# A change to a kernel

A Trainium2 kernel in raw Bass for eight cores. Each change is traced through the code before it is run; then its result is given, and at the end why.

## The inputs

From the reference program:

~~~python
kernel_name = 'mk_hybrid_d1_jaxref_1024_71bbf6'
~~~

The reference program's inputs, by name, type and shape, before any split over the cores:

~~~text
L0_attn_a_in_features: float32 [8, 4096, 1024]
L0_attn_a_w_q: float32 [1024, 1024]
L0_attn_a_w_k: float32 [1024, 1024]
L0_attn_a_w_v: float32 [1024, 1024]
L0_attn_a_w_o: float32 [1024, 1024]
L0_attn_b_Wq: float32 [16, 1024, 64]
L0_attn_b_Wk: float32 [16, 1024, 64]
L0_attn_b_Wv: float32 [16, 1024, 64]
L0_attn_b_Wo: float32 [1024, 1024]
L0_attn_b_gamma: float32 [1024]
L0_attn_b_beta: float32 [1024]
L0_ffn_Win: float32 [1024, 64]
L0_ffn_bin_: float32 [64]
L0_ffn_W1: float32 [64, 16]
L0_ffn_b1: float32 [64, 16]
L0_ffn_W2: float32 [64, 16]
L0_ffn_b2: float32 [64]
L0_ffn_Wout: float32 [64, 1024]
L0_ffn_bout: float32 [1024]
~~~

## The kernel

This version passes the check below. Parts that the changes do not touch are left out, as marked.

~~~python
import numpy as np
import concourse.bass as bass
import concourse.mybir as mybir
from concourse.bass_utils import run_bass_kernel_spmd
from contextlib import ExitStack
F32 = mybir.dt.float32
BF16 = mybir.dt.bfloat16
AF = mybir.ActivationFunctionType
ALU = mybir.AluOpType
AXX = mybir.AxisListType.X
S, DM = 4096, 1024
NH = 16
NQA, QA = 16, 256
NQ2 = 8
LN_EPS = 1e-5
LNB_EPS = 1e-3
SHIFT = 60.0
ENGS = ("sync", "gpsimd", "tensor", "vector", "scalar")
ATTACH = ("gpsimd", "vector", "scalar")
class Sem:
    __slots__ = ("h", "n")
    def __init__(self, h):
        self.h = h
        self.n = 0
class Prog:
    def __init__(self):
        self.streams = {k: [] for k in ENGS}
    def op(self, eng, build, sem=None, inc=1):
        dma = inc != 1
        if sem is None:
            self.streams[eng].append(("op", build, None, 0, 0, dma))
        else:
            sem.n += inc
            self.streams[eng].append(("op", build, sem, inc, sem.n, dma))
    def queue_at(self, eng, build, sem, inc, cnt):
        self.streams[eng].append(("op", build, sem, inc, cnt, True))
    def wait(self, eng, sem, val=None):
        v = sem.n if val is None else val
        if v <= 0:
            return
        self.streams[eng].append(("wait", sem, v))
# ... lines 42 to 77 left out
                    def emit(e, b=build, a=att, k=k, h=sem.h if k else None):
                        ins = b(e)
                        if a is not None:
                            ins = ins.wait_op(a[0], a[1], "sem-ge")
                        if k:
                            ins.then_inc(h, k)
# ... lines 84 to 105 left out
def make_ctx(nc, p, EN, dsem, dr, alloc):
    cx = Ctx()
    cx.dr = dr
    cx.dsem = dsem
    def E(eng, fn, *after):
        for t in after:
            if t is not None:
                need(t)
                p.wait(eng, t[0], t[1])
        s = EN[eng]
        p.op(eng, fn, s)
        return (s, s.n)
    cx.clock = 0.0
    cx.put_off = []
    cx.order = 0
    def defer(delay, fn, token=None):
        cx.order += 1
        cx.put_off.append((cx.clock + delay, cx.order, fn, token))
    def next_off():
        z = min(cx.put_off, key=lambda z: z[:2])
        cx.put_off.remove(z)
        z[2]()
    def release(limit):
        while cx.put_off and min(z[0] for z in cx.put_off) <= limit:
            next_off()
    def need(tok):
        while any(z[3] == tok for z in cx.put_off):
            next_off()
    def tick(cost):
        cx.clock += cost
        release(cx.clock)
    cx.defer, cx.release, cx.tick, cx.need = defer, release, tick, need
    cx.next_off = next_off
    def DL(delay, out, in_, sem, *after, eng="sync", turn=False):
        assert eng == "sync" or not turn
        sem.n += 16
        tok = (sem, sem.n)
        def start(e_):
            if turn:
                return e_.dma_start_transpose(out=out, in_=in_)
            return e_.dma_start(out=out, in_=in_)
        def go():
            for t in after:
                if t is not None:
                    need(t)
                    p.wait(eng, t[0], t[1])
            p.queue_at(eng, start, sem, 16, tok[1])
        defer(delay, go, tok)
        return tok
    cx.DL = DL
    def D(eng, out, in_, sem, *after):
        for t in after:
            if t is not None:
                need(t)
                p.wait(eng, t[0], t[1])
        p.op(eng, lambda e_: e_.dma_start(out=out, in_=in_), sem, 16)
        return (sem, sem.n)
    cx.E, cx.D = E, D
    cx.ident = ident = alloc("ident", [128, 128], BF16)
    cx.ones128 = ones128 = alloc("ones128", [128, 128], BF16)
    cx.onesf = onesf = alloc("onesf", [128, 1], F32)
    cx.stack2 = stack2 = alloc("stack2", [128, 64], F32)
    cx.win = alloc("win", [128, 8, 128], BF16)
    cx.wout = alloc("wout", [65, DM], BF16)
    cx.g_aug = g_aug = alloc("g_aug", [65, QA], BF16)
    cx.lnfT = alloc("lnfT", [128, 8, QA], BF16)
    cx.ff = alloc("ff", [128, 5, QA], F32)
    cx.rstdB = alloc("rstdB", [128, 32], F32)
    cst = alloc("cst", [128, 50], F32)
    cx.w1p, cx.nb1p, cx.w2p = cst[:, 0:8], cst[:, 8:16], cst[:, 16:24]
    cx.binp, cx.b2c, cx.gcon = cst[:, 24:25], cst[:, 25:26], cst[:, 26:27]
    cx.epsa, cx.epsn, cx.epsb = cst[:, 28:29], cst[:, 29:30], cst[:, 30:31]
    cx.bnst = alloc("bnst", [128, 2, 2, 6], F32)
    cx.mv = alloc("mv", [128, 2, 2, 2], F32)
    cx.rst = alloc("rst", [128, 2, 2, 2], F32)
    cx.small = cst[:, 32:50]
    cx.W = alloc("wts", [128, 16384], BF16)
    cx.xp = alloc("xp", [128, 4, DM], F32)
    cx.lnt_buf = alloc("lnt", [128, 2, DM], BF16)
# ... lines 185 to 193 left out
        cx.cst_in = D("scalar", dst[64:128, :], dr[src][:, 8:16], cs)
    m0 = E("vector", lambda e_: e_.memset(ident, 0.0))
    cx.k_ident = E("gpsimd", lambda e_: e_.affine_select(
        out=ident, in_=ident, compare_op=ALU.not_equal, fill=1.0,
        base=0, pattern=[[-1, 128]], channel_multiplier=1), m0)
# ... lines 199 to 201 left out
        fill=1.0, base=0, pattern=[[-1, 64]], channel_multiplier=1), m1)
    cx.k_stack = E("gpsimd", lambda e_: e_.affine_select(
        out=stack2, in_=stack2, compare_op=ALU.not_equal,
        fill=1.0, base=-64, pattern=[[-1, 64]], channel_multiplier=1), s0_)
# ... lines 206 to 210 left out
    cx.k_const = E("vector", lambda e_: e_.memset(cx.epsn, 1e-6))
    cx.bn_free = None
    cx.lnf_free = None
    cx.s_free = None
    cx.ga_free = None
    def new_rings(banks, lnt, nlnt):
        cx.FB = banks
        cx.f_free = [None] * len(banks)
        cx.f_n = 0
        cx.lnt = lnt
        cx.lnt_free = [None] * nlnt
        cx.lnt_n = 0
    cx.new_rings = new_rings
    def bank():
        i = cx.f_n % len(cx.FB)
        cx.f_n += 1
        return i, cx.FB[i], cx.f_free[i]
    cx.bank = bank
    def lnt_slot():
        i = cx.lnt_n % len(cx.lnt_free)
        cx.lnt_n += 1
        return i, cx.lnt_free[i]
    cx.lnt_slot = lnt_slot
# ... lines 234 to 245 left out
        cx.bn_free = a
        return a
    def ln_rstd(u, a, eps):
        mv, rst = cx.mv, cx.rst
        l1 = E("scalar", lambda e_: e_.activation(
            rst[:, u, 1, :], mv[:, u, :, 1:2].rearrange("p a b -> p (a b)"), AF.Ln,
            bias=eps), a, cx.k_const)
        return E("scalar", lambda e_: e_.activation(
            rst[:, u, 0, :], rst[:, u, 1, :], AF.Exp, scale=-0.5), l1)
    cx.ln_stats, cx.ln_rstd = ln_stats, ln_rstd
    def affine(tile, u, t, tok):
        i, free = lnt_slot()
        lnt = cx.lnt
        return i, E("vector", lambda e_: e_.tensor_scalar(
            lnt[:, i, :], tile, cx.mv[:, u, t, 0:1], cx.rst[:, u, 0, t:t + 1],
            ALU.subtract, ALU.mult), tok, free)
    cx.affine = affine
# ... lines 263 to 272 left out
        cx.lnt_free[slot] = tr
# ... lines 274 to 277 left out
        cx.f_free[i] = ev
        yield 0.21
        return ev
    cx.transpose_tile = transpose_tile
    def ffn(tiles, u, ready, engs, stored):
        st = {}
        lnfT, ff, g_aug = cx.lnfT, cx.ff, cx.g_aug
        s_sb, hA, hB, gA, gB = (ff[:, i, :] for i in range(5))
        def stats():
            st["a"] = ln_stats(tiles, u, ready())
            yield 0.0
        def rstd():
            st["r"] = ln_rstd(u, st["a"], cx.epsa)
            yield 0.0
        def aff(t):
            st[t] = affine(tiles[t], u, t, st["r"])
            yield 0.0
        def tr(t):
            i, tok = st[t]
            st["e", t] = yield from transpose_tile(
                i, tok, lnfT[:, :, t * 128:(t + 1) * 128], engs[t], cx.lnf_free)
# ... lines 299 to 313 left out
        def mid(jj):
            for j in (jj, jj + 1):
                hb = (hA, hB)[j % 2]
                st["h", j] = E("vector", lambda e_, j=j, hb=hb: e_.tensor_scalar(
                    hb, s_sb, cx.w1p[:, j:j + 1], cx.nb1p[:, j:j + 1],
                    ALU.mult, ALU.max), st["s"], cx.nb1_ok, st["g"][j % 2])
            acc(jj)
            acc(jj + 1)
            yield 0.0
        def acc(j):
            hb, gb = (hA, hB)[j % 2], (gA, gB)[j % 2]
            if j < 2:
                st["g"][j % 2] = E("vector", lambda e_: e_.tensor_scalar(
                    gb, hb, cx.w2p[:, j:j + 1], None, ALU.mult),
                    st["h", j], st["g"][j % 2])
            else:
                st["g"][j % 2] = E("vector", lambda e_: e_.scalar_tensor_tensor(
                    gb, hb, cx.w2p[:, j:j + 1], gb, ALU.mult, ALU.add),
                    st["h", j], st["g"][j % 2])
        def stack():
            i, bk, free = bank()
            E("tensor", lambda e_: e_.matmul(
                bk[0:64, 0:QA], stack2, gA, start=True, stop=False),
                st["g"][0], free, cx.k_stack)
            yield 0.45
            mm = E("tensor", lambda e_: e_.matmul(
                bk[0:64, 0:QA], stack2, gB, start=False, stop=True), st["g"][1])
            cx.s_free = mm
            ev = E("vector", lambda e_: e_.tensor_scalar(
# ... lines 343 to 347 left out
        def outp(t, oh):
            i, bk, free = bank()
            mm = E("tensor", lambda e_: e_.matmul(
                bk, g_aug[:, t * 128:(t + 1) * 128],
                cx.wout[:, oh * 512:(oh + 1) * 512], start=True, stop=True),
                st["ga"], free, cx.wout_ok)
            cx.ga_free = mm
# ... lines 355 to 359 left out
            yield 0.25
        def store():
            stored(st["x"])
            yield 0.0
        out = [(0.0, stats, 0.0), (0.0, rstd, 3.2), (0.0, lambda: aff(0), 1.0),
               (0.0, lambda: aff(1), 0.0), (0.85, lambda: tr(0), 1.6),
               (0.85, lambda: tr(1), 0.2), (0.98, proj, 1.8)]
        out += [(0.0, lambda j=j: mid(j), 0.9 if j else 0.7) for j in range(0, 8, 2)]
        out += [(0.9, stack, 3.0)]
        out += [(0.25, lambda t=t, oh=oh: outp(t, oh), 0.5 if t or oh else 0.9)
                for t in range(2) for oh in range(2)]
        out += [(0.0, store, 0.5)]
        st["tr"] = lambda: ("e", 1) in st
        cx.ffn_tr = st["tr"]
        return out
    cx.ffn = ffn
    return cx
class Filler:
    def __init__(self, cx, main, chain=(), jump=False):
        self.cx = cx
        self.jump = jump
        self.main = list(main)
        self.chain = list(chain)
        self.total = sum(z[0] for z in self.main) + sum(z[0] for z in self.chain)
        self.done = 0.0
        self.cur = None
        self.from_chain = False
        self.ready = cx.clock + (self.chain[0][2] if self.chain else 0.0)
    def pick(self, full, force):
        m, a = self.main, self.chain
        ok = bool(a) and (len(a[0]) < 4 or a[0][3]())
        if ok and self.cx.clock >= self.ready - 1e-9 and not (full and a[0][0] > 0.0):
            return True
        if full:
            return None
        held = bool(m) and len(m[0]) > 2 and not m[0][2]()
        if m and not held:
            return False
        if ok and (force or (self.jump and not m)):
            self.cx.tick(max(0.0, self.ready - self.cx.clock))
            return True
        if m and force:
            return False
        return None
    def between(self):
        a = self.chain
        while a and not self.jump and a[0][0] == 0.0 and not (self.from_chain and self.cur is not None):
            if self.cx.clock < self.ready - 1e-9 or not (len(a[0]) < 4 or a[0][3]()):
                return
            for _ in a.pop(0)[1]():
                pass
            if a:
                self.ready = self.cx.clock + a[0][2]
    def run(self, upto, force=False):
        while True:
            self.between()
            full = self.done >= upto - 1e-9
            if self.cur is None:
                if not self.main and not self.chain:
                    return
                which = self.pick(full, force)
                if which is None:
                    return
                self.from_chain = which
                self.cur = (self.chain if which else self.main).pop(0)[1]()
            elif full:
                return
            for cost in self.cur:
                self.done += cost
                self.cx.tick(cost)
                if cost == 0.0:
                    continue
                break
            else:
                self.cur = None
                if self.from_chain and self.chain:
                    self.ready = self.cx.clock + self.chain[0][2]
    def rest(self):
        self.run(1e9, True)
    def close(self):
        while self.main or (self.cur is not None and not self.from_chain):
            self.run(self.done + 0.2, True)
        while self.cur is not None:
            self.run(self.done + 0.2, True)
        left, self.chain = self.chain, []
        return left
def emit_phase_a(p, cx, alloc, psum, early):
    E, D, dsem, dr = cx.E, cx.D, cx.dsem, cx.dr
    bank, affine = cx.bank, cx.affine
    cx.b_ok, cx.xs_ok, cx.a_done = {}, {}, False
    XT = alloc("XT", [128, 8, S], BF16)
    V = alloc("Va", [128, 32, DM], BF16)
    M = cx.W[:, 0:8192].rearrange("p (a b) -> p a b", a=8)
    G = cx.W[:, 8192:16384].rearrange("p (a b) -> p a b", a=8)
# ... lines 454 to 464 left out
    SB = [psum("SA0"), psum("SA1")]
    AVB = [[psum(f"AV{t}{h}") for h in range(2)] for t in range(2)]
    cx.new_rings([psum("FA0"), psum("FA1")], lnt, 2)
    Vflat = V.rearrange("p a b -> p (a b)")
    def wstg(s):
        return Vflat[:, s * 2048:(s + 1) * 2048].bitcast(F32)
# ... lines 471 to 474 left out
    def load_pair(c, src):
        k = c % 2
        toks = pair_free[k]
        for t in range(2):
            r0 = c * QA + t * 128
            tok = D("sync", xp[:, k, t, :], src[r0:r0 + 128, :], xsem[k], *toks)
        return tok
    def pair(c):
        return [xp[:, c % 2, 0, :], xp[:, c % 2, 1, :]]
    xt_ok = {}
    q_ok = {}
    q_free = [None, None]
    v_ok = {}
    neg_ok = {}
    negc_free = [None, None]
    sq_free = [None]
    x_in_ok = {}
    x_res_ok = {}
    x1_ok = {}
    def xt_tile(c, t):
        r0 = c * QA + t * 128
        return XT[:, :, r0:r0 + 128]
# ... lines 497 to 508 left out
        cx.f_free[i] = ev
        v_ok[(kt, oh)] = ev
# ... lines 511 to 523 left out
        cx.f_free[i] = ev
        q_ok[c] = ev
        yield 0.22
    def norm_sq(c, g):
        return E("vector", lambda e_: e_.tensor_tensor(
            sq, qb[:, c % 2, 4 * g:4 * g + 4, :],
            qb[:, c % 2, 4 * g:4 * g + 4, :], ALU.mult), q_ok[c], sq_free[0])
    def norm_mm(c, g, tok):
        i, bk, free = bank()
        for h in range(4):
            mm = E("tensor", lambda e_, h=h: e_.matmul(
                bk[:, 0:QA], ones128, sq[:, h, :], start=(h == 0), stop=(h == 3)),
                tok, free)
        sq_free[0] = mm
        k = 2 * (c % 2) + g
        a = E("vector", lambda e_: e_.reduce_max(
            nmx[:, k:k + 1], bk[:, 0:QA], axis=AXX), mm)
        cx.f_free[i] = a
        return a
# ... lines 543 to 555 left out
    def v_pieces(c):
        return [(1.75, lambda t=t, oh=oh: v_piece(c, t, oh))
                for t in range(2) for oh in range(2)]
    def q_pieces(c):
        return [(0.9, lambda jc=jc: q_piece(c, jc)) for jc in range(8)]
    def norm_pieces(c):
        st = {}
        def sq_(g):
            st["q"] = norm_sq(c, g)
            yield 0.0
        def mm_(g):
            st["m"] = norm_mm(c, g, st["q"])
            yield 0.45
        def fin():
            norm_fin(c, st["m"])
            yield 0.0
        return [(0.0, lambda: sq_(0)), (0.45, lambda: mm_(0)), (0.0, lambda: sq_(1)),
                (0.45, lambda: mm_(1)), (0.0, fin)]
    def main_pieces(c, with_q=True):
        v, n = v_pieces(c), norm_pieces(c)
        if not with_q:
            return n[0:1] + v[0:1] + n[1:3] + v[1:2] + n[3:] + v[2:]
        q = q_pieces(c)
        return (q[0:4] + n[0:1] + q[4:6] + n[1:2] + q[6:8] + n[2:3] + v[0:1] + n[3:]
                + v[1:])
    def t_pieces(c):
        k = c % 2
        st = {}
        def stats():
            st["a"] = cx.ln_stats(pair(c), 0, [x_in_ok[c]])
            yield 0.0
        def rstd():
            st["r"] = cx.ln_rstd(0, st["a"], cx.epsa)
            yield 0.0
        def aff(t):
            st[t] = affine(pair(c)[t], 0, t, st["r"])
            yield 0.0
        def tr(t):
            i, tok = st[t]
            st["e", t] = yield from cx.transpose_tile(
                i, tok, xt_tile(c, t), "scalar" if t else "vector")
            if t == 1:
                xt_ok[c] = [st["e", 0], st["e", 1]]
        def refill():
            pair_free[k] = [st[0][1], st[1][1]]
            if c >= 2:
                x_res_ok[c - 2] = load_pair(c - 2, dr["x"])
            yield 0.0
# ... lines 604 to 606 left out
    def f_pieces(c):
        k = c % 2
        st = {}
        def stored(tok):
            st["x"] = tok
            for t in range(2):
                r0 = c * QA + t * 128
                st["o"] = D("sync", dr["xs1"][r0:r0 + 128, :], pair(c)[t], xst[k], tok)
            cx.xs_ok[c] = st["o"]
        def lnb():
            st["b"] = cx.ln_stats(pair(c), 1, [st["x"]])
            yield 0.0
        def lnb_rstd():
            r = cx.ln_rstd(1, st["b"], cx.epsa)
            cx.rstd_ok = E("vector", lambda e_: e_.tensor_copy(
                cx.rstdB[:, 2 * c:2 * c + 2], cx.rst[:, 1, 0, :]), r)
            st["r"] = r
            yield 0.0
        def lnb_out(t):
            i, tok = affine(pair(c)[t], 1, t, st["r"])
            r0 = c * QA + t * 128
            cx.lnt_free[i] = cx.b_ok[2 * c + t] = D(
                "sync", dr["b_scr"][r0:r0 + 128, :], lnt[:, i, :], bst[i], tok)
            st["a"] = tok
            yield 0.0
        def again():
            pair_free[k] = [st["o"], st["a"]]
            cx.pair_free = pair_free[0] + pair_free[1]
            cx.a_done = c == NQA - 1
            if c + 4 < NQA:
                x_in_ok[c + 4] = load_pair(c + 4, dr["x"])
            elif c + 2 < NQA:
                x_res_ok[c + 2] = load_pair(c + 2, dr["x"])
            yield 0.0
        return cx.ffn(pair(c), 1, lambda: [x1_ok[c]], ("vector", "scalar"), stored) + [
            (0.0, lnb, 0.3), (0.0, lnb_rstd, 2.8), (0.0, lambda: lnb_out(0), 1.0),
            (0.0, lambda: lnb_out(1), 0.3), (0.0, again, 0.5)]
    s_bank_free = [None, None]
    s_count = [0]
    exp_end, act_end = [0.0, 0.0], [0.0]
    av_free = [[None, None], [None, None]]
    att_free = [[] for _ in range(4)]
    asum_free = [None]
    def attention(c, fill, reserve, prev_end):
        kcs = [2 * c, 2 * c + 1] + list(range(2 * c))
        n = len(kcs)
        base = s_count[0]
        s_count[0] += n
        par = c % 2
        at = {}
        total = fill.total
        q_last = [None]
        def s_step(i):
            kc = kcs[i]
            qo = 128 if kc == 2 * c + 1 else 0
            g = base + i
            bk = SB[g % 2]
            for jc in range(8):
                mm = E("tensor", lambda e_, jc=jc: e_.matmul(
                    bk[:, qo:QA], XT[:, jc, kc * 128:(kc + 1) * 128],
                    qb[:, par, jc, qo:QA], start=(jc == 0), stop=(jc == 7)),
                    q_ok[c], s_bank_free[g % 2], *xt_ok[c])
            q_last[0] = mm
            cx.tick(max(0.0, exp_end[g % 2] - cx.clock) + 0.88 * (QA - qo) / QA)
            act_end[0] = exp_end[g % 2] = max(act_end[0], cx.clock + 0.15) + 0.42
            sl = g % 4
            a = att[:, sl, :]
            ex = E("scalar", lambda e_: e_.activation(
                a[:, qo:QA], bk[:, qo:QA], AF.Exp, bias=negC[:, par:par + 1]),
                mm, neg_ok[c], *att_free[sl])
            s_bank_free[g % 2] = ex
            negc_free[par] = ex
            tok = ex
            if kc >= 2 * c:
                mo = 128 * (kc - 2 * c)
                tok = E("gpsimd", lambda e_: e_.affine_select(
                    out=a[:, mo:mo + 128], in_=a[:, mo:mo + 128],
                    compare_op=ALU.is_ge, fill=0.0, base=0,
                    pattern=[[1, 128]], channel_multiplier=-1), ex)
            at[i] = tok
        def av_step(i):
            kc = kcs[i]
            sl = (base + i) % 4
            tok = at[i]
            a = att[:, sl, :]
            qo = 128 if kc == 2 * c + 1 else 0
            if i == 0:
                ad = E("vector", lambda e_: e_.tensor_copy(asum, a), tok, asum_free[0])
            else:
                ad = E("vector", lambda e_: e_.tensor_tensor(
                    asum[:, qo:QA], asum[:, qo:QA], a[:, qo:QA], ALU.add),
                    tok, at["sum"])
            at["sum"] = ad
            for t in range(2):
                if kc == 2 * c + 1 and t == 0:
                    continue
                end = n - 1 if (c > 0 or t == 1) else 0
                for oh in range(2):
                    mm = E("tensor", lambda e_, t=t, oh=oh, end=end: e_.matmul(
                        AVB[t][oh], att[:, sl, t * 128:(t + 1) * 128],
                        V[:, kc, oh * 512:(oh + 1) * 512],
                        start=(i == 0), stop=(i == end)),
                        tok, av_free[t][oh] if i == 0 else None, v_ok[(kc, oh)])
            cx.tick(0.86 if kc != 2 * c + 1 else 0.43)
            att_free[sl] = [mm, ad]
            at["av"] = mm
        s_step(0)
        s_step(1)
        if prev_end:
            prev_end()
        fill.run(reserve)
        for i in range(n):
            if i + 2 < n:
                s_step(i + 2)
            left = max(1, n - 1)
            fill.run(reserve + (total - reserve) * min(1.0, (i + 1) / left))
            av_step(i)
        fill.rest()
        q_free[par] = q_last[0]
        cx.last_exp = negc_free[par]
        def end():
            fi, fb, ffree = bank()
            for t in range(2):
                dm = E("tensor", lambda e_, t=t: e_.matmul(
                    fb[:, t:t + 1], asum[:, t * 128:(t + 1) * 128],
                    onesf, start=True, stop=True), at["sum"], ffree, k_const)
            asum_free[0] = dm
            d1 = E("vector", lambda e_: e_.tensor_scalar(
# ... lines 735 to 737 left out
            for t in range(2):
                for oh in range(2):
                    sl = slice(oh * 512, (oh + 1) * 512)
                    ev = E("vector", lambda e_, t=t, oh=oh, sl=sl: e_.scalar_tensor_tensor(
                        xp[:, par, t, sl], AVB[t][oh], rec[:, t:t + 1],
                        xp[:, par, t, sl], ALU.mult, ALU.add),
                        at["av"], d2, x_res_ok[c])
                    av_free[t][oh] = ev
            x1_ok[c] = cx.last_read = ev
            cx.last_mm = dm
        return end
    wq_t = [XT[:, k, 2048:3072] for k in range(8)]
    wk_t = [XT[:, k, 3072:4096] for k in range(8)]
# ... lines 751 to 760 left out
    def issue(i):
        nm, k, dst = order[i]
        s = i % 12
        loads[i] = D("sync", wstg(s), dr[nm][k * 128:(k + 1) * 128, :], wsem[s],
                     stg_free[s])
    def cast(i):
        nm, k, dst = order[i]
        s = i % 12
        if i % 2:
            tok = E("vector", lambda e_: e_.tensor_copy(dst, wstg(s)), loads[i])
        else:
            tok = E("scalar", lambda e_: e_.activation(dst, wstg(s), AF.Copy), loads[i])
        stg_free[s] = tok
        if i + 12 < 32:
            issue(i + 12)
        return tok
# ... lines 777 to 788 left out
    def emit(pieces):
        Filler(cx, [z[:2] for z in pieces]).rest()
    six = [SB[0], SB[1], AVB[0][0], AVB[0][1], AVB[1][0], AVB[1][1]]
    six_free = [None] * 6
    def ffn_constants():
# ... lines 794 to 798 left out
        cx.wout_ok = E("vector", lambda e_: e_.tensor_copy(cx.wout[64:65, :], wout_f[64:65, 0:DM]), wl)
# ... lines 800 to 802 left out
        cx.nb1_ok = E("vector", lambda e_: e_.tensor_scalar(
            cx.nb1p, cx.nb1p, -1.0, None, ALU.mult), gp)
        i, bk, free = bank()
        gm = E("tensor", lambda e_: e_.matmul(
            bk[0:64, 0:1], cx.stack2, cc[:, 0:1], start=True, stop=True), gr, free, cx.k_stack)
        cx.gcon_ok = E("vector", lambda e_: e_.tensor_tensor(
            cx.gcon[0:64, :], bk[0:64, 0:1], cx.b2c[0:64, :], ALU.add), gm)
        cx.f_free[i] = cx.gcon_ok
    def product(lc, rc, lhs, rhs, dst, between, after):
        mm = {}
        for k in range(8):
# ... lines 814 to 818 left out
            between(k)
        done = []
        def evac(u):
            o = dst[:, u // 2, (u % 2) * 512:(u % 2 + 1) * 512]
            if u % 2:
                tok = E("vector", lambda e_: e_.tensor_copy(o, six[u % 6]), mm[u])
            else:
                tok = E("scalar", lambda e_: e_.activation(o, six[u % 6], AF.Copy), mm[u])
            six_free[u % 6] = tok
            done.append(tok)
        for u in range(6):
            evac(u)
        for u in range(6, 16):
# ... lines 832 to 837 left out
            after(u)
        return [done[-2], done[-1]]
    tp = [t_pieces(0), t_pieces(1)]
    tok = [cast(i_) for i_ in range(6)]
    emit(tp[0][:4])
    tok += [cast(i_) for i_ in range(6, 16)]
    def transposes(k):
        if k == 3:
            emit(tp[0][4:])
            emit(tp[1][:4])
            x_in_ok[2] = load_pair(2, dr["x"])
    turn = list(range(16, 32))
    def more_casts(u):
        if u == 7:
            emit(tp[1][4:])
            x_in_ok[3] = load_pair(3, dr["x"])
        for _ in range(2):
            if turn:
                tok.append(cast(turn.pop(0)))
    m_ok = product(tok[0:16:2], tok[1:16:2], wq_t, wk_t, M, transposes, more_casts)
    emit(q_pieces(0))
# ... lines 859 to 863 left out
    def between(k):
        if rest:
            emit([rest.pop(0)])
    g_ok = product(tok[16:32:2], tok[17:32:2], wv_t, wo_t, G, between, lambda u: None)
    for i_ in range(2):
        s_bank_free[i_] = six_free[i_]
    for u in range(2, 6):
        av_free[(u - 2) // 2][u % 2] = six_free[u]
    emit(v_pieces(0))
    wb_sem = dsem("wb")
    wb_rows = [(nm, k) for nm in ("wk_b", "wq_b", "wv_b", "wo_b") for k in range(8)]
    end = None
    for c in range(NQA):
        if c == NQA - 1:
            early(p, cx, [q_ok[c], v_ok[2 * c + 1, 1]], (wb_sem, wb_sem.n))
        main = []
        if c + 1 < NQA:
            main = main_pieces(c + 1, with_q=(c > 0))
        T = t_pieces(c + 2) if c + 2 < NQA else []
        F = f_pieces(c - 1) if c > 0 else []
        if F and T:
            chain = (F[0:9] + T[0:1] + F[9:11] + T[1:2] + F[11:12] + T[2:4] + F[12:14]
                     + T[4:5] + F[14:16] + T[5:] + F[16:])
        else:
            chain = F or T
        end = attention(c, Filler(cx, main, chain, True), 4.6 if main else 0.0, end)
        for _ in range(4 if c else 0):
            if wb_rows:
                nm, k = wb_rows.pop(0)
                p.op("gpsimd", lambda e_, nm=nm, k=k: e_.dma_start(
                    out=dr[nm + "_s"][k * 128:(k + 1) * 128, :],
                    in_=dr[nm][k * 128:(k + 1) * 128, :]), wb_sem, 16)
    end()
    return f_pieces(NQA - 1)
def weight_view(cx, s):
    return cx.W[:, s * 4096:(s + 1) * 4096].rearrange("p (a b) -> p a b", a=8)
def token_view(cx):
    return cx.W[:, 12288:16384].rearrange("p (a b) -> p a b", a=8)
def half_source(dr, nm, half):
    return dr[nm + "_s"].rearrange("(c p) o -> p c o", p=128)[:, :, half * 512:(half + 1) * 512]
def early_loads(p, cx, read, cast):
    dr = cx.dr
    cx.wsem = [cx.dsem(f"wr{i}") for i in range(3)]
    cx.bsem = [cx.dsem(f"bt{i}") for i in range(4)]
    cx.w_first, cx.bt_first = [], []
    for t in range(4):
        after = [cx.b_ok[t]] + (read if t == 0 else [])
        cx.bt_first.append(cx.DL(0.0, token_view(cx)[:, :, t * 128:(t + 1) * 128],
                                 dr["b_scr"][t * 128:t * 128 + 128, :], cx.bsem[t],
                                 *after, turn=True))
    for s, nm in enumerate(("wk_b", "wq_b", "wv_b")):
        cx.w_first.append(cx.DL(0.0, weight_view(cx, s), half_source(dr, nm, 0),
                                cx.wsem[s], cast))
def emit_phase_b(p, cx, alloc, psum, psum2, last_ffn):
    E, D, dsem, dr = cx.E, cx.D, cx.dsem, cx.dr
    bank, DL = cx.bank, cx.DL
    VB = alloc("VB", [128, 32, 16, 65], BF16)
    kr = alloc("krB", [128, 2, S], BF16)
    qr = alloc("qrB", [128, 2, 512], BF16)
    BT = token_view(cx)
    U = alloc("U", [65, 2, 2, 512], F32)
    RB = alloc("RB", [64, 2, 512], F32)
    DN = alloc("DN", [32, 2, 32], F32)
    att = alloc("attB", [128, 3, 2, 512], BF16)
    CTX = alloc("CTX", [128, 2, 8, 512], BF16)
# ... lines 929 to 944 left out
    SS = [psum2("SB0"), psum2("SB1")]
    AV = psum2("AVB")
    left = [cx.last_mm, cx.last_exp, cx.last_read]
    gsem = dsem("gb")
    D("sync", gamB, dr["gam"].rearrange("(a b) -> a b", a=1).to_broadcast([128, DM]), gsem,
      *left)
    gb_ok = D("sync", betB, dr["bet"].rearrange("(a b) -> a b", a=1).to_broadcast([128, DM]),
              gsem)
    z1 = E("vector", lambda e_: e_.memset(sel32, 0.0), *left)
    E("vector", lambda e_: e_.memset(sel32[0:64, 0:16], 1.0), z1)
    k_sel32 = E("vector", lambda e_: e_.memset(sel32[64:128, 16:32], 1.0), z1)
    z2 = E("vector", lambda e_: e_.memset(sel8, 0.0))
    k_sel8 = E("gpsimd", lambda e_: e_.affine_select(
        out=sel8, in_=sel8, compare_op=ALU.not_equal, fill=1.0,
        base=0, pattern=[[-16, 8]], channel_multiplier=1), z2)
    k_ones = E("vector", lambda e_: e_.memset(VB[:, :, :, 64:65], 1.0))
# ... lines 961 to 972 left out
    def w_load():
        n = w_next[0]
        if n >= len(seq):
            return
        w_next[0] += 1
        nm, half, i = seq[n]
        s = n % 3
        w_at[seq[n]] = (weight_view(cx, s), DL(
            3.0 if seq[n][0] == "wv_b" and seq[n][1] == 0 else 0.5,
            weight_view(cx, s), half_source(dr, nm, half), wsem[s], w_free[s]), s)
    def w_done(key, tok):
        assert key == seq[w_next[0] - 3] if w_next[0] < len(seq) else True
        w_free[w_at[key][2]] = tok
        w_load()
# ... lines 987 to 997 left out
    v_ok = {}
# ... lines 999 to 1004 left out
    def ev_eng(n):
        return "scalar" if n <= 3 else "vector"
    def copy_out(eng, out, in_, scale, *after):
        if eng == "scalar":
            return E("scalar", lambda e_: e_.activation(out, in_, AF.Copy, scale=scale), *after)
        return E("vector", lambda e_: e_.tensor_scalar(out, in_, scale, None, ALU.mult), *after)
    def bt_pieces(n):
        def load(t):
            r0 = n * 512 + t * 128
            tok = DL(0.0, BT[:, :, t * 128:(t + 1) * 128], dr["b_scr"][r0:r0 + 128, :],
                     bsem[t], bt_free[t], cx.b_ok[4 * n + t], turn=True)
            bt_ok[n] = (bt_ok.get(n) or []) + [tok]
            yield 0.0
        return [(0.0, lambda t=t: load(t)) for t in range(4)]
    def kq_piece(kind, n, pr):
        nm, scr, scale = (("wk_b", "k_scr", 1.0), ("wq_b", "q_scr", 0.125))[kind == "q"]
        key = (nm, pr // 4, n)
        w, w_ok, _ = w_at[key]
        i, bk, free = bank()
        for c in range(8):
            mm = E("tensor", lambda e_, c=c: e_.matmul(
                bk, w[:, c, (pr % 4) * 128:(pr % 4 + 1) * 128], BT[:, c, :],
                start=(c == 0), stop=(c == 7)), *(bt_ok[n] + [free, w_ok]))
            if c < 7:
                yield 0.25
        if pr % 4 == 3:
            w_done(key, mm)
        s = kst_n[0] % 3
        kst_n[0] += 1
        ev = copy_out(("vector", ev_eng(n))[pr % 2], kst[:, s, :], bk, scale,
                      mm, *kst_free[s])
        cx.f_free[i] = ev
        o = DL(2.5, dr[scr][pr, :, n * 512:(n + 1) * 512], kst[:, s, :], kssem[s], ev)
        (k_ok if kind == "k" else q_ok)[n, pr] = o
        z = sq_n[0] % 4
        sq_n[0] += 1
        sqt = E("vector", lambda e_: e_.tensor_tensor(
            sq[:, z, :], kst[:, s, :], kst[:, s, :], ALU.mult), ev, sq_free[z])
        kst_free[s] = [o, sqt]
        sq_of[kind, pr] = (z, sqt)
        yield 0.25
    def norm_piece(kind, n, g):
        i, bk, free = bank()
        for j in range(4):
            z, sqt = sq_of[kind, 4 * g + j]
            mm = E("tensor", lambda e_, j=j, z=z: e_.matmul(
                bk[32 * j:32 * j + 32, :], sel32, sq[:, z, :], start=True, stop=True,
                tile_position=(0, 32 * j)), sqt, free, k_sel32)
            sq_free[z] = mm
        dst = (nkn if kind == "k" else nq)[:, g:g + 1]
        a = E("vector", lambda e_: e_.reduce_max(dst, bk, axis=AXX), mm)
        cx.f_free[i] = a
        st_free[kind, g] = a
        yield 0.4
    def bound1(n, g):
        v = slice(g, g + 1)
        if n == 0:
            a = E("vector", lambda e_: e_.tensor_copy(nk[:, v], nkn[:, v]), st_free["k", g])
        else:
            b = E("vector", lambda e_: e_.tensor_copy(nk2[:, v], nk[:, v]), st_free["nk", g])
            a = E("vector", lambda e_: e_.tensor_max(nk[:, v], nk2[:, v], nkn[:, v]),
                  b, st_free["k", g])
        st_free["nk", g] = a
        m = E("vector", lambda e_: e_.tensor_tensor(cv[:, v], nq[:, v], nk[:, v], ALU.mult),
              a, st_free["q", g])
        l = E("scalar", lambda e_: e_.activation(
            cv[:, v], cv[:, v], AF.Ln, bias=cx.epsn, scale=1.02), m)
        st_free["cv", g] = E("scalar", lambda e_: e_.activation(
            cv[:, v], cv[:, v], AF.Exp, scale=0.5), l)
        yield 0.0
    def bound2(n, g):
        w = slice(8 * g, 8 * g + 8)
        u = slice(4 * g, 4 * g + 4)
        c_ = E("vector", lambda e_: e_.tensor_scalar(
            csel[:, w], sel8, cv[:, g:g + 1], 1.01, ALU.mult, ALU.mult),
            st_free["cv", g], k_sel8)
        yield 0.0
        i, bk, free = bank()
        mm = E("tensor", lambda e_: e_.matmul(
            bk[:, 0:8], ones128, csel[:, w], start=True, stop=True), c_, free)
        yield 0.3
        hv = bk[:, 0:8].rearrange("p (a b) -> p a b", b=2)
        a = E("vector", lambda e_: e_.reduce_max(cmx[:, u], hv, axis=AXX), mm)
        cx.f_free[i] = a
        neg_ok[n, g] = E("vector", lambda e_: e_.tensor_scalar(
            negC[n % 2][:, u], cmx[:, u], -1.0, SHIFT, ALU.mult, ALU.add),
            a, neg_free[n % 2][g])
        yield 0.0
    def v_piece(n, half, t):
        key = ("wv_b", half, n)
        w, w_ok, _ = w_at[key]
        kt = 4 * n + t
        i, bk, free = bank()
        for c in range(8):
            mm = E("tensor", lambda e_, c=c: e_.matmul(
                bk, BT[:, c, t * 128:(t + 1) * 128], w[:, c, :],
                start=(c == 0), stop=(c == 7)), *(bt_ok[n] + [free, w_ok]))
            if c < 7:
                yield 0.25
        if t == 3:
            w_done(key, mm)
        bt_free[t] = mm
        ev = copy_out(("vector", ev_eng(n))[t % 2], VB[:, kt, 8 * half:8 * half + 8, 0:64],
                      bk.rearrange("p (h x) -> p h x", h=8), 1.0, mm)
        cx.f_free[i] = ev
        v_ok[kt, half] = ev
        yield 0.25
    def half_pieces(n, g, ops=()):
        k = [(2.0, lambda pr=pr: kq_piece("k", n, pr)) for pr in range(4 * g, 4 * g + 4)]
        q = [(2.0, lambda pr=pr: kq_piece("q", n, pr)) for pr in range(4 * g, 4 * g + 4)]
        v = [(2.0, lambda t=t: v_piece(n, g, t)) for t in range(4)]
        nk_, nq_ = [(0.4, lambda z=z: norm_piece(z, n, g)) for z in ("k", "q")]
        b1, b2 = (0.0, lambda: bound1(n, g)), (0.3, lambda: bound2(n, g))
        o = list(ops) + v[1:]
        return k + v[0:1] + [nk_] + q + o[0:1] + [nq_, b1] + o[1:2] + [b2] + o[2:]
    xsem = [dsem(f"xb{i}") for i in range(4)]
    osem = [dsem("ob0"), dsem("ob1")]
    x_free = [[], [], [], []]
    x_out = set()
    y_free = [None, None]
    ctx_ok = {}
    ctx_free = [None, None]
    def prev_pieces(m):
        st = {}
        CX = CTX[:, m % 2, :, :]
        def load():
            for t in range(4):
                r0 = m * 512 + t * 128
                st["x", t] = DL(1.0, xt[:, t, :], dr["xs1"][r0:r0 + 128, :], xsem[t],
                                cx.xs_ok[2 * m + t // 2], *(x_free[t] or cx.pair_free))
            yield 0.0
        def op(t, oh):
            if (m, 7) not in ctx_ok:
# ... lines 1138 to 1173 left out
        def rstd(g):
            st["r", g] = cx.ln_rstd(0, st["a", 2 * g + 1], cx.epsb)
            yield 0.0
        def norm(t):
            y = yt[:, t % 2, :]
            a = E("vector", lambda e_: e_.scalar_tensor_tensor(
                y, y, cx.mv[:, 0, t % 2, 0:1], gamB, ALU.subtract, ALU.mult),
                st["r", t // 2], gb_ok)
            b = E("vector", lambda e_: e_.scalar_tensor_tensor(
                xt[:, t, :], y, cx.rst[:, 0, 0, t % 2:t % 2 + 1], xt[:, t, :],
                ALU.mult, ALU.add), a, st["xb", t])
            y_free[t % 2] = b
            st["x3", t] = b
            yield 0.0
        def stored(g, tok):
            for t in (2 * g, 2 * g + 1):
                r0 = m * 512 + t * 128
                o = DL(2.0, dr["out"][r0:r0 + 128, :], xt[:, t, :], osem[g], tok)
            for t in (2 * g, 2 * g + 1):
                x_free[t] = [o]
            x_out.add((m, g))
# ... lines 1195 to 1197 left out
        ops[1][0] = ops[1][0] + (lambda: ("x3", 1) in st,)
        chain = []
        for g in range(2):
            t = 2 * g
# ... lines 1202 to 1225 left out
    pairs = [(i, pr) for i in range(NQ2) for pr in range(8)]
    def kq_load(x):
        if x >= len(pairs):
            return
        i, pr = pairs[x]
        s = x % 2
        nt = 512 * (i + 1)
        for nn in range(i + 1):
            cx.need(k_ok[nn, pr])
            p.wait("sync", *k_ok[nn, pr])
        cx.need(q_ok[i, pr])
        a = D("sync", qr[:, s, :], dr["q_scr"][pr, :, i * 512:(i + 1) * 512], qrsem[s],
              q_ok[i, pr], kq_free[s])
        b = D("sync", kr[:, s, 0:nt], dr["k_scr"][pr, :, 0:nt], krsem[s])
        kq_in[x] = (a, b)
    exp_end, act_end = {}, [0.0]
    steps = []
    for x, (i, pr) in enumerate(pairs):
        kcs = [4 * i + j for j in range(4)] + list(range(4 * i))
        for n, kc in enumerate(kcs):
            steps.append((x, i, pr, kc, n, len(kcs)))
    at = {}
    def span(i, kc, n, cnt):
        j = kc - 4 * i
        return 128 * j if 0 <= j and n < cnt - 1 else 0
    def s_step(g):
        x, i, pr, kc, n, cnt = steps[g]
        qo = span(i, kc, n, cnt)
        s = x % 2
        bk = SS[g % 2]
        a, b = kq_in[x]
        for h in range(2):
            mm = E("tensor", lambda e_, h=h: e_.matmul(
                bk[:, h, qo:512], kr[64 * h:64 * h + 64, s, kc * 128:(kc + 1) * 128],
                qr[64 * h:64 * h + 64, s, qo:512], start=True, stop=True,
                tile_position=(64 * h, 0)), a, b, s_free[g % 2], *(left if g < 2 else []))
        if n == cnt - 1:
            kq_free[s] = mm
        sl = g % 3
        ex = E("scalar", lambda e_: e_.activation(
            att[:, sl, :, qo:512], bk[:, :, qo:512], AF.Exp,
            bias=negC[i % 2][:, pr:pr + 1]), mm, neg_ok[i, pr // 4], att_free[sl])
        w_ = (512 - qo) / 512.0
        cx.tick(max(0.0, exp_end.get(g - 2, 0.0) - cx.clock) + 0.42 * w_)
        act_end[0] = exp_end[g] = max(act_end[0], cx.clock + 0.1) + 0.19 + 0.853 * w_
        s_free[g % 2] = ex
        neg_free[i % 2][pr // 4] = ex
        tok = ex
        j = kc - 4 * i
        if j >= 0:
            hi = 128 * j + 128
            tok = E("gpsimd", lambda e_: e_.affine_select(
                out=att[:, sl, :, qo:hi], in_=att[:, sl, :, qo:hi],
                compare_op=ALU.is_ge, fill=0.0, base=qo - 128 * j,
                pattern=[[0, 2], [1, hi - qo]], channel_multiplier=-1), ex)
        at[g] = tok
    def av_step(g):
        x, i, pr, kc, n, cnt = steps[g]
        qo = span(i, kc, n, cnt)
        sl = g % 3
        for h in range(2):
            mm = E("tensor", lambda e_, h=h: e_.matmul(
                AV[0:65, h, qo:512], VB[:, kc, 2 * pr + h, :], att[:, sl, h, qo:512],
                start=(n == 0), stop=(n == cnt - 1)),
                at[g], av_free[0] if n == 0 else None, v_ok[kc, pr // 4], k_ones,
                *(left if g == 0 else []))
        cx.tick(max(0.0, exp_end[g] - cx.clock) + 0.43 * (512 - qo) / 512.0)
        att_free[sl] = mm
        return mm
    def scaled(x):
        while x >= 0 and pairs[x] not in ctx_ok:
            cx.next_off()
    def finish(x, mm):
        scaled(x - 2)
        i, pr = pairs[x]
        s = x % 2
        u = U[:, s, :, :]
        ev = E("vector", lambda e_: e_.tensor_copy(u, AV[0:65, :, :]), mm, *u_free[s])
        av_free[0] = ev
        dn = DL(2.4, DN[:, s, :], u[64:65, :, :].rearrange("p a b -> p (a b)"), dsm[s], ev,
                eng="gpsimd")
        st = {}
        def recip():
            scaled(x - 1)
            a = E("vector", lambda e_: e_.tensor_scalar(
                DN[:, s, :], DN[:, s, :], 1e-37, None, ALU.max), dn)
            b = E("vector", lambda e_: e_.reciprocal(DN[:, s, :], DN[:, s, :]), a)
            st["r"] = DL(0.8, dr["r_scr"][s].rearrange("(p c) -> p c", c=32), DN[:, s, :],
                         rsm[s], b, eng="gpsimd")
            st["b"] = DL(3.4, RB.rearrange("p a b -> p (a b)"),
                         dr["r_scr"][s].rearrange("(a b) -> a b", a=1).to_broadcast([64, 1024]),
                         rbs, st["r"], rb_free[0], eng="gpsimd")
        def scale():
            for h in range(2):
                o = CTX[64 * h:64 * h + 64, i % 2, pr, :]
                tok = E("vector", lambda e_, h=h, o=o: e_.tensor_tensor(
                    o, u[0:64, h, :], RB[:, h, :], ALU.mult), st["b"], ctx_free[i % 2])
            rb_free[0] = tok
            u_free[s] = [tok, dn]
            ctx_ok[i, pr] = tok
        cx.defer(8.0, recip)
        cx.defer(18.0, scale)
    def width(g):
        x, i, pr, kc, n, cnt = steps[g]
        return 512 - span(i, kc, n, cnt)
    fill = Filler(cx, half_pieces(0, 0), last_ffn)
    chain = fill.close()
    kq_load(0)
    kq_load(1)
    s_step(0)
    s_step(1)
    for i in range(NQ2):
        ld, ops = [], [[], []]
        if i >= 1:
            ld, ops, more = prev_pieces(i - 1)
            chain = chain + more
        main = half_pieces(i, 1, ops[0])
        main = main[:6] + ld + main[6:]
        if i + 1 < NQ2:
            main += bt_pieces(i + 1) + ops[1] + half_pieces(i + 1, 0)
        else:
            main += ops[1]
        fill = Filler(cx, main, chain)
        mine = [gg for gg in range(len(steps)) if steps[gg][1] == i]
        act = sum(0.19 + 2 * width(gg) * 0.000833 for gg in mine)
        acc = 0.0
        for gg in mine:
            x, _, pr, kc, n, cnt = steps[gg]
            if n == 0 and x > 0 and x + 1 < len(pairs):
                while pairs[x + 1] not in q_ok:
                    fill.run(fill.done + 0.2, True)
                kq_load(x + 1)
            if gg + 2 < len(steps):
                nx = steps[gg + 2]
                while (nx[1], nx[2] // 4) not in neg_ok:
                    fill.run(fill.done + 0.2, True)
                s_step(gg + 2)
            acc += 0.19 + 2 * width(gg) * 0.000833
            pace = 1.0 if i + 1 < NQ2 else 1.6
            fill.run(fill.total * min(1.0, pace * acc / act) + (1.3 if n == 0 else 0.0))
            while (kc, pr // 4) not in v_ok:
                fill.run(fill.done + 0.2, True)
            mm = av_step(gg)
            if n == cnt - 1:
                finish(x, mm)
        chain = fill.close()
    ld, ops, more = prev_pieces(NQ2 - 1)
    L0, L1, F0, F1 = more[0:5], more[5:10], more[10:27], more[27:]
    order = (chain + ld + ops[0] + L0 + ops[1] + F0[0:4] + L1[0:2] + F0[4:6] + L1[2:4]
             + F0[6:7] + L1[4:] + F0[7:11] + F1[0:1] + F0[11:12] + F1[1:3] + F0[12:14]
             + F1[3:4] + F0[14:] + F1[4:])
    Filler(cx, [z[:2] for z in order]).rest()
    cx.release(1e9)
def build_nc():
    nc = bass.Bass("TRN2", target_bir_lowering=False)
    def din(name, shape):
        return nc.dram_tensor(name, shape, F32, kind="ExternalInput").ap()
    def scratch(name, shape, dt):
        return nc.dram_tensor(name, shape, dt, kind="Internal").ap()
    dr = {"x": din("x", [S, DM])}
    for n in ("wq_a", "wk_a", "wv_a", "wo_a", "wq_b", "wk_b", "wv_b", "wo_b"):
        dr[n] = din(n, [DM, DM])
    for n, shape in (("gam", [DM]), ("bet", [DM]), ("f_win", [DM, 64]), ("f_bin", [64]),
                     ("f_w1", [64, 16]), ("f_b1", [64, 16]), ("f_w2", [64, 16]),
                     ("f_b2", [64]), ("f_wout", [64, DM]), ("f_bout", [DM])):
        dr[n] = din(n, shape)
    dr["out"] = nc.dram_tensor("out", [S, DM], F32, kind="ExternalOutput").ap()
# ... lines 1393 to 1408 left out
    EN = {eng: Sem(top.enter_context(nc.semaphore("s_" + eng))) for eng in ENGS}
    dsems = []
    def dsem(name):
        s_ = Sem(top.enter_context(nc.semaphore("d_" + name)))
        dsems.append(s_)
        return s_
    def allocators(stack):
        def alloc(name, shape, dt):
            return stack.enter_context(nc.sbuf_tensor(name, shape, dt)).ap()
        def psum(name):
            return stack.enter_context(nc.psum_tensor(name, [128, 512], F32)).ap()
        def psum2(name):
            return stack.enter_context(nc.psum_tensor(name, [128, 2, 512], F32)).ap()
        return alloc, psum, psum2
    cx = make_ctx(nc, p, EN, dsem, dr, allocators(top)[0])
# ... lines 1424 to 1434 left out
        def _(eng):
            for fn in p.streams["sync"]:
                fn(eng)
        @block.gpsimd
        def _(eng):
            for fn in p.streams["gpsimd"]:
                fn(eng)
        @block.tensor
        def _(eng):
            for fn in p.streams["tensor"]:
                fn(eng)
        @block.vector
        def _(eng):
            for fn in p.streams["vector"]:
                fn(eng)
        @block.scalar
        def _(eng):
            for fn in p.streams["scalar"]:
                fn(eng)
    top.close()
    return nc
_CACHE = {}
def kernel(L0_attn_a_in_features, L0_attn_a_w_q, L0_attn_a_w_k, L0_attn_a_w_v,
# ... lines 1458 to 1461 left out
    B = x.shape[0]
# ... lines 1463 to 1478 left out
~~~

## The check

Each version is built for the chip and then run in the instruction-level simulator with its race detector on. The run must end, and the outputs must be finite and agree with the reference within bounds. A version can fail by a data race, a semaphore race, a deadlock, NaN or inf, wrong values, a read of memory that it has not written, or a refusal by the build. The simulator fills memory that was never written with NaN and refuses most reads of bytes that still belong to an earlier tile.

## Change 1, to the kernel above

~~~diff
--- before.py
+++ after.py
@@ -375,6 +375,7 @@
     cx.ffn = ffn
     return cx
 class Filler:
+    log = False
     def __init__(self, cx, main, chain=(), jump=False):
         self.cx = cx
         self.jump = jump
@@ -421,7 +422,9 @@
                 if which is None:
                     return
                 self.from_chain = which
-                self.cur = (self.chain if which else self.main).pop(0)[1]()
+                zz = (self.chain if which else self.main).pop(0)
+                self.cur = zz[1]()
+                if getattr(self,'log',False): print('%.1f done %.1f %s %s'%(self.cx.clock-self.t0,self.done,'chain' if which else '   main',self.cur.__name__), 'FORCE' if force else '')
             elif full:
                 return
             for cost in self.cur:
@@ -638,7 +641,9 @@
             elif c + 2 < NQA:
                 x_res_ok[c + 2] = load_pair(c + 2, dr["x"])
             yield 0.0
-        return cx.ffn(pair(c), 1, lambda: [x1_ok[c]], ("vector", "scalar"), stored) + [
+        ff_ = cx.ffn(pair(c), 1, lambda: [x1_ok[c]], ("vector", "scalar"), stored)
+        ff_[0] = ff_[0] + (lambda: c in x1_ok,)
+        return ff_ + [
             (0.0, lnb, 0.3), (0.0, lnb_rstd, 2.8), (0.0, lambda: lnb_out(0), 1.0),
             (0.0, lambda: lnb_out(1), 0.3), (0.0, again, 0.5)]
     s_bank_free = [None, None]
@@ -713,6 +718,7 @@
         s_step(0)
         s_step(1)
         if prev_end:
+            fill.run(0.4 * reserve)
             prev_end()
         fill.run(reserve)
         for i in range(n):
@@ -886,7 +892,7 @@
                      + T[4:5] + F[14:16] + T[5:] + F[16:])
         else:
             chain = F or T
-        end = attention(c, Filler(cx, main, chain, True), 4.6 if main else 0.0, end)
+        end = attention(c, Filler(cx, main, chain, True), 6.0 if main else 0.0, end)
         for _ in range(4 if c else 0):
             if wb_rows:
                 nm, k = wb_rows.pop(0)
@@ -1109,6 +1115,9 @@
         cx.f_free[i] = ev
         v_ok[kt, half] = ev
         yield 0.25
+    def strips(x):
+        kq_load(x)
+        yield 0.0
     def half_pieces(n, g, ops=()):
         k = [(2.0, lambda pr=pr: kq_piece("k", n, pr)) for pr in range(4 * g, 4 * g + 4)]
         q = [(2.0, lambda pr=pr: kq_piece("q", n, pr)) for pr in range(4 * g, 4 * g + 4)]
@@ -1116,6 +1125,8 @@
         nk_, nq_ = [(0.4, lambda z=z: norm_piece(z, n, g)) for z in ("k", "q")]
         b1, b2 = (0.0, lambda: bound1(n, g)), (0.3, lambda: bound2(n, g))
         o = list(ops) + v[1:]
+        if n == 0 and g == 0:
+            o = [(0.0, lambda x=x: strips(x)) for x in range(2)] + o
         return k + v[0:1] + [nk_] + q + o[0:1] + [nq_, b1] + o[1:2] + [b2] + o[2:]
     xsem = [dsem(f"xb{i}") for i in range(4)]
     osem = [dsem("ob0"), dsem("ob1")]
@@ -1330,8 +1341,6 @@
         return 512 - span(i, kc, n, cnt)
     fill = Filler(cx, half_pieces(0, 0), last_ffn)
     chain = fill.close()
-    kq_load(0)
-    kq_load(1)
     s_step(0)
     s_step(1)
     for i in range(NQ2):
@@ -1346,29 +1355,34 @@
         else:
             main += ops[1]
         fill = Filler(cx, main, chain)
+        fill.log = i==99; fill.t0=cx.clock
         mine = [gg for gg in range(len(steps)) if steps[gg][1] == i]
         act = sum(0.19 + 2 * width(gg) * 0.000833 for gg in mine)
         acc = 0.0
-        for gg in mine:
+        run = 2 if i <= 4 else 1
+        for gg in mine[::run]:
             x, _, pr, kc, n, cnt = steps[gg]
             if n == 0 and x > 0 and x + 1 < len(pairs):
                 while pairs[x + 1] not in q_ok:
                     fill.run(fill.done + 0.2, True)
                 kq_load(x + 1)
-            if gg + 2 < len(steps):
-                nx = steps[gg + 2]
+            for g2 in range(gg + 2, min(gg + 2 + run, len(steps))):
+                nx = steps[g2]
                 while (nx[1], nx[2] // 4) not in neg_ok:
                     fill.run(fill.done + 0.2, True)
-                s_step(gg + 2)
-            acc += 0.19 + 2 * width(gg) * 0.000833
+                s_step(g2)
+            for g1 in range(gg, gg + run):
+                acc += 0.19 + 2 * width(g1) * 0.000833
             pace = 1.0 if i + 1 < NQ2 else 1.6
             fill.run(fill.total * min(1.0, pace * acc / act) + (1.3 if n == 0 else 0.0))
-            while (kc, pr // 4) not in v_ok:
+            while (steps[gg][3], pr // 4) not in v_ok or (steps[gg + run - 1][3], pr // 4) not in v_ok:
                 fill.run(fill.done + 0.2, True)
-            mm = av_step(gg)
-            if n == cnt - 1:
+            for g1 in range(gg, gg + run):
+                mm = av_step(g1)
+            if n + run == cnt:
                 finish(x, mm)
-        chain = fill.close()
+        if fill.log: print('end of steps at %.1f'%(cx.clock-fill.t0), fill.total, fill.done)
+        c0=cx.clock; chain = fill.close(); print('chunk',i,'clock %.1f'%cx.clock,'closing %.1f'%(cx.clock-c0),'left',len(chain))
     ld, ops, more = prev_pieces(NQ2 - 1)
     L0, L1, F0, F1 = more[0:5], more[5:10], more[10:27], more[27:]
     order = (chain + ld + ops[0] + L0 + ops[1] + F0[0:4] + L1[0:2] + F0[4:6] + L1[2:4]
~~~

### Trace

1. Hunks in the diff's order.
 - `Filler.log = False`, and a print in `run` guarded by it. No buffer.
 - `f_pieces`: the first ffn piece gets a fourth element, `lambda: c in x1_ok`.
 - Phase A `attention`: `fill.run(0.4 * reserve)` before `prev_end()`. Touches the FA banks, `qb`, `XT`.
 - Reserve goes from 4.6 to 6.0.
 - Phase B: new piece `strips(x)` calls `kq_load(x)`; two of them go into `half_pieces(0, 0)`, and the direct calls `kq_load(0)`, `kq_load(1)` go. Touches `qr`, `kr`, `qrsem`, `krsem`.
 - Phase B step loop: `run = 2 if i <= 4 else 1`, so two `s_step` are emitted, then filler, then two `av_step`. Touches SS, `att`, AV, `att_free`, `s_free`.
 - Prints.

2. Logging. `fill.t0` is set on the instance right after construction, and `fill.log = i==99` is never true for i in 0..7. In phase A the class value False applies. `zz[1]()` builds the same generator as before. No effect on the streams.

3. The guard on `ff_[0]`. `stats` was `(0.0, stats, 0.0)`, so adding a tuple gives length 4, and `pick` tests `len(a[0]) < 4 or a[0][3]()`. Does anything stall for ever? For chunk c the chain starts with F of c-1, and `x1_ok[c-1]` is set inside `end`, which `prev_end()` calls before the second `fill.run`. During the early `fill.run` with force False a false guard returns False or None, and None returns. For `last_ffn`, `end()` has run before `f_pieces(NQA - 1)` is built, so the guard is true.

4. Early filler before `prev_end()`. At c=1, reserve 6.0 gives a limit of 2.4; pieces come from `main_pieces(2)`: q pieces of 0.9 and so on. Could a half-emitted piece and `end` share a bank? The new rings hold FA0 and FA1. A suspended piece holds one, and `end` calls `bank()` and receives the other, with its `f_free` as the wait. After that the held piece resumes in its own bank. The tail of `end` that records the freeing is left out, but the indexing does not collide.

5. Other resources of that early filler. q pieces for chunk c+1 write `qb[:, (c+1)%2]`, last read by S of c-1; `q_free[par] = q_last[0]` was set when attention c-1 returned. `negc_free` likewise holds the last exp of c-1. `asum` is read by `end` and rewritten by `av_step(0)`; `asum_free[0] = dm` is set in `end`, still before `av_step(0)`. `av_free` is also set in `end` before the first AV matmul. At c=15 reserve is 0.0, so the early call is full at once, and the chain head is guarded. These close; the body of `q_piece` is partly left out.

6. `strips`. In `half_pieces(0,0)` the list is k, v0, nk, q, then `o[0:1]` = strip 0, nq, b1, strip 1, b2, v1..v3. `kq_load(0)` needs `k_ok[0,0]` and `q_ok[0,0]`; `kq_load(1)` needs `k_ok[0,1]` and `q_ok[0,1]`. All four k and q pieces precede strip 0, so the keys exist, and `cx.need` flushes the deferred stores before the sync wait. `fill.close()` drains main before `s_step(0)` reads `kq_in[0]`. `kq_load` is defined before the piece runs. Sync waits on `left` were queued earlier with the `gamB` load. Closed.

7. The paired loop: trip counts. cnt = 4i+4 is 4, 8, 12, 16, 20 for i = 0..4, all even, so pairs never straddle two x, and `n + run == cnt` fires on the last pair (for run 1, n+1 == cnt, as before). At n == 0 of x, `s_step` was emitted up to gg+1, so the last S of x-1 is out and `kq_free` for strip x+1 is right. When gg+2 and gg+3 belong to x+1, `kq_in[x+1]` was filled at n == 0 for x > 0, and by strip 1 for x = 0. At i=4 to i=5 the lead is two steps in both modes.

8. SS banks. Start: `s_step(0)`, `s_step(1)`. At gg=0 come `s_step(2)` into SS[0], waiting on `s_free[0]` = exp 0, and `s_step(3)` into SS[1], waiting on exp 1. Both exps are already emitted, so the waits name the right tokens. Fine.

9. The `att` ring. It is `alloc("attB", [128, 3, 2, 512], BF16)` and both steps use `sl = g % 3`. Question: is three enough when two S steps go out before two AV steps? At gg=0 the live slots are 0 and 1. `s_step(2)` writes slot 2. `s_step(3)` writes slot 3 % 3 = 0. Its exp waits on `mm, neg_ok[i, pr // 4], att_free[sl]`, where `att_free[0]` still has its initial value, because `av_step(0)`, which sets `att_free[sl] = mm`, has not been emitted. `av_step(0)` then reads slot 0, waiting on `at[0]`, the mask made from exp 0, not on step 3.

10. Middle trip, gg=6: `s_step(8)` uses slot 2, free by AV 5, emitted. `s_step(9)` uses slot 0; `att_free[0]` is AV 3, while slot 0 holds step 6, whose AV comes later in the program. So exp 9 overwrites step 6's probabilities with no wait on AV 6. Every even gg with i <= 4 repeats this, and the old order (AV gg before S gg+3) did not have it.

11. Is AV(gg) ordered after exp(gg+3) by some other path, which would leave only wrong values? TensorE's queue order puts AV(gg) after S(gg+3), but that orders nothing against ScalarE, which starts exp after S(gg+3) finishes. A filler matmul between them could wait on a later ScalarE evacuation: `ev_eng(n)` is "scalar" for n <= 3 and odd pieces, but a bank's token is awaited only when that bank is taken again. For i = 4 the pieces have n = 4 and 5, and `ev_eng` gives "vector", leaving only `bound1` on ScalarE occasionally. Many pairs therefore have no path, and ScalarE's write and TensorE's read of one slot are unordered. The engines run independently and synchronise only through semaphores, as the Trainium skill states in its architecture page.

12. Effects elsewhere: AV accumulation start and stop flags follow n and cnt unchanged, and `av_free[0]` is set by `finish` before the next x's AV. Those hold. The build has no reason in the printed lines to object, and all waits name earlier increments, so no deadlock is visible.

13. Weighing: phase A closes apart from left-out bodies. In phase B the three-slot `att` ring is overrun by the paired schedule: exp(gg+3) writes slot gg % 3 with no order against AV(gg). Where a chance path orders them the values would be wrong instead, but unordered pairs are many. The forecast is a data race on `attB`, with wrong values as the second possibility.

Verdict before the run: it fails with a data race (chance of passing: 3 in 100).

### Result

The version failed with a data race.

~~~text
RaceCondition: Single-core race (core 0)
WRITE(attB) without proper synchronization with prior op WRITE(attB) which is Pool instruction #73, but this WRITE is only synchronized with Pool instructions through #72.
Prior Instruction I-1246 :  PL TensorScalarAffineSelect wait:S[s_scalar]>=665 out=[dt.bfloat16@attB_set:[[3072, 128], [512, 2], [1, 128]]] in=[R[Pool_zero], dt.bfloat16@attB_set:[[3072, 128], [512, 2], [1, 128]]] base=0 pattern=[[0, 2], [1, 128]] channel_multiplier=-1 compare_op=AluOpType.is_ge fill_value=nan  update:S[s_gpsimd]++1
Current Instruction I-21924 : ACT Activation wait:S[s_tensor]>=999 out=[dt.bfloat16@attB_set:[[3072, 128], [1, 1024]]] in=[dt.float32@SB1_set:[[1024, 128], [1, 1024]], dt.float32@negCB_set:[[16, 128], [1, 1]], 1, 0] func=ActivationFunctionType.Exp  update:S[s_scalar]++1
~~~

## Trying a fix

Steps 9 and 10 found this fault. The ACT exp from `SB1` is an odd, full-width step such as `gg+3`; it overwrites `attB` while Pool #73, the older mask write, is covered only through #72. A repair must make the second exp wait for AV(gg); holding it keeps paired matmuls and needs no fourth slot.

~~~diff
--- before.py
+++ after.py
@@ -1273,4 +1273,9 @@
         if n == cnt - 1:
             kq_free[s] = mm
+        return mm
+    def s_exp(g, mm):
+        x, i, pr, kc, n, cnt = steps[g]
+        qo = span(i, kc, n, cnt)
+        bk = SS[g % 2]
         sl = g % 3
         ex = E("scalar", lambda e_: e_.activation(
@@ -1342,6 +1347,6 @@
     fill = Filler(cx, half_pieces(0, 0), last_ffn)
     chain = fill.close()
-    s_step(0)
-    s_step(1)
+    s_exp(0, s_step(0))
+    s_exp(1, s_step(1))
     for i in range(NQ2):
         ld, ops = [], [[], []]
@@ -1367,9 +1372,14 @@
                     fill.run(fill.done + 0.2, True)
                 kq_load(x + 1)
+            held = None
             for g2 in range(gg + 2, min(gg + 2 + run, len(steps))):
                 nx = steps[g2]
                 while (nx[1], nx[2] // 4) not in neg_ok:
                     fill.run(fill.done + 0.2, True)
-                s_step(g2)
+                ms = s_step(g2)
+                if g2 == gg + 3:
+                    held = ms
+                else:
+                    s_exp(g2, ms)
             for g1 in range(gg, gg + run):
                 acc += 0.19 + 2 * width(g1) * 0.000833
@@ -1380,4 +1390,7 @@
             for g1 in range(gg, gg + run):
                 mm = av_step(g1)
+                if held is not None:
+                    s_exp(gg + 3, held)
+                    held = None
             if n + run == cnt:
                 finish(x, mm)
~~~

Exp(gg+3) is now emitted after `av_step(gg)`, so `att_free` names the AV that read the slot, and that AV waited for its Pool mask. The score bank stays held until that exp, which is emitted before the next pair needs it. Every token still refers to an earlier emission, so no wait cycle arises, and no memory is added. The remaining risk is a second fault in left-out bodies, such as phase A's early filler; that seems small. Chance of passing: 87 in 100.

The patched version passed the check.

The run confirms that holding exp(gg+3) until `av_step(gg)` has been emitted removes the race on `attB`; the patched version was not run on a chip. The patch cures the fault and keeps the paired matmuls. It gives up starting that exp before AV(gg) ends. "A repair must make the second exp wait for AV(gg)" is too strong: four slots with `g % 4` would remove the overlap, if SBUF has room.

## Why change 1 failed

The rule that decides the case comes from the code: a slot's release token names its last reader only if that reader is emitted before the next writer takes the token. Before the change `av_step(gg)` preceded `s_step(gg + 3)`, so `att_free[sl] = mm` held AV(gg), and through `at[gg]` its mask too.

A chip could be harmed: AV(gg) sits behind S(gg+3) in the TensorE queue, exp(gg+3) can overwrite its operand, and the Trainium skill's architecture page says engines synchronise only through semaphores.

The trace in hindsight. The forecast was right. Steps 9 and 10 decided it, and both recount correctly. The trace named the ScalarE write against TensorE's read; the message reports the same lost wait as ScalarE write against Pool write, a pair it did not list.

Step 11 is false in "leaving only `bound1` on ScalarE occasionally": at i = 4 `prev_pieces(3)` is also built, and its `rstd` calls `cx.ln_rstd`, two ScalarE activations. Step 11 is also false in "a bank's token is awaited only when that bank is taken again": `v_ok[kt, half] = ev` is the same token, it is a ScalarE evacuation for odd t with n <= 3, and `av_step` itself awaits `v_ok[kc, pr // 4]`. The race stands regardless: such a wait can only put AV(gg) after exp(gg+3), and it does not put exp(gg+3) after the mask of step gg, which is the order that the message misses.

Steps 4 and 5 rested partly on left-out lines of `end` and `q_piece`. The patched version keeps the early fill, the `c in x1_ok` guard and `strips`, and it passed with them in place, though no run tested any of them alone. No second fault showed.

To carry over. When a software pipeline is regrouped to issue more producers before their consumers, recount live ring slots at the deepest point, and check that each slot's release token is set by the latest consumer before the new write takes it, including masks ordered only through that consumer.
